# A change to a kernel

A Trainium2 kernel in raw Bass. Each change is traced through the code before it is run; then its result is given, and at the end why.

## The inputs

From the reference program:

~~~python
kernel_name = 'mk_conv_seq_d1_conv_nchw128_b465c2'
~~~

The reference program's inputs, by name, type and shape:

~~~text
x: float32 [32, 128, 28, 28]
L0_conv_conv_w: float32 [8, 128, 128, 3, 3]
L0_conv_conv_b: float32 [8, 128]
L0_conv_ih_w1: float32 [32, 128]
L0_conv_ih_b1: float32 [32]
L0_conv_ih_w2: float32 [384, 32]
L0_conv_ih_b2: float32 [384]
L0_conv_hh_w1: float32 [32, 128]
L0_conv_hh_b1: float32 [32]
L0_conv_hh_w2: float32 [384, 32]
L0_conv_hh_b2: float32 [384]
~~~

## The kernel

This version passes the check below. Parts that the changes do not touch are left out, as marked.

~~~python
import concourse.bass as bass
from concourse import mybir
from contextlib import ExitStack
B, C, H, W, L, R = 32, 128, 28, 28, 8, 32
PIX = H * W
HALF = W // 2
ROW = W + 2
STAGES = 4
ITERS = B + STAGES - 1
# ... lines 10 to 33 stand in the diff
        if task.looped:
            total = total + (task.i - LOOP_FROM) * sum(weight(t) for t in tasks_of(LOOP_FROM))
        else:
# ... lines 37 to 46 stand in the diff
def attending(task):
    return before(task, lambda t: int(t.layer > 0))
def made_before(task, own):
    return 1 + before(task, lambda t: own(t) + int(starts_image(t))) + int(starts_image(task))
# ... lines 51 to 95 stand in the diff
    table, count, per_loop, loop_base = {}, 0, 0, 0
# ... lines 97 to 105 stand in the diff
            per_loop = count - loop_base
    return table, loop_base, per_loop
PASSES, LOOP_BASE, PER_LOOP = pass_table()
def pass_number(kind, task):
    if not task.looped:
        return PASSES[kind, task.i, task.half, task.stage]
# ... lines 112 to 118 stand in the diff
    with ExitStack() as ctx:
        def sb(name, shape, dt=f32):
            return ctx.enter_context(nc.sbuf_tensor(name, shape, dt))
        def ps(name):
# ... lines 123 to 140 stand in the diff
        scratch = hist_all[:, sum(KEEP[:4]):sum(KEEP)].rearrange("p s n -> p (s n)")
        at = 0
        gathered = scratch[:, at:at + TERMS * 128].rearrange("p (t o) -> p t o", t=TERMS)
        middle, outer, half_middle = (scratch[:, at + (TERMS + k) * 128:at + (TERMS + k + 1) * 128] for k in range(3))
        at += (TERMS + 3) * 128
# ... lines 146 to 150 left out
        relu_out = sb("relu_out", [128, 2, H, W])
        x_in = sb("x_in", [128, PIX])
        x_out = sb("x_out", [128, PIX])
        state = sb("state", [128, STAGES, 3, L])
        pix_sum = sb("pix_sum", [128, 2, 1])
        query = sb("query", [128, 2, 1])
        products = sb("products", [128, 2, L])
        neg_max = sb("neg_max", [128, 2, 1])
        weights = sb("weights", [128, 2, L])
        weight_sum = sb("weight_sum", [128, 2, 1])
        inv_sum = sb("inv_sum", [128, 2, 1])
        factors = sb("factors", [128, 2, L])
        pooled_terms = sb("pooled_terms", [128, 2, L])
        pooled = sb("pooled", [128, 2, 1])
# ... lines 165 to 179 left out
        SEQ = 15
        conv_ps = [ps("conv_ps0"), ps("conv_ps1"), ps("conv_ps2")]
        prep_ps = conv_ps[2]
        side_ps = ps("side_ps")
        score_ps = side_ps[:, 0, 0:L]
# ... lines 185 to 194 left out
        w_lo_done = sem("w_lo_done")
# ... lines 196 to 201 left out
        pair_taken = sem("pair_taken")
# ... lines 203 to 205 left out
        w_gathered = sem("w_gathered")
        w_formed = sem("w_formed")
        prep_link = sem("prep_link")
        relu_done = sem("relu_done")
        query_ready = sem("query_ready")
        products_ready = sem("products_ready")
        scores_ready = sem("scores_ready")
        max_ready = sem("max_ready")
        exp_ready = sem("exp_ready")
        pooled_ready = sem("pooled_ready")
        attended = sem("attended")
        state_ready = sem("state_ready")
        link = sem("link")
# ... lines 219 to 224 left out
        pass_done = sem("pass_done")
# ... lines 226 to 230 left out
        out_stored = sem("out_stored")
        block = ctx.enter_context(nc.Block())
        def lane(task):
            return (task.i - task.stage) % STAGES
# ... lines 235 to 241 stand in the diff
        def parities(ap):
# ... lines 243 to 253 stand in the diff
            return feeding(Task(i - 1, 1, 0)) - 1 if not isinstance(i, int) or i else 0
        def image_terms(i):
            return forming(Task(i - 1, 1, 0)) - 1 if not isinstance(i, int) or i else 0
        def last_reader(stage, i, half):
            if half:
# ... lines 259 to 262 left out
        def wait_buffer_free(eng, stage, i, half):
# ... lines 264 to 267 left out
        def _(sp):
# ... lines 269 to 285 left out
            def iteration(i):
                if not isinstance(i, int) or i + 1 < B:
                    sp.wait_ge(operand_ready, image_operand(i) + 1)
                    sp.dma_start(x_in[:, :], x[i + 1].rearrange("c h w -> c (h w)")).then_inc(x_loaded, 16)
                if isinstance(i, int) and i < STAGES - 1:
                    for l in (2 * i + 2, 2 * i + 3):
                        sp.wait_ge(w_transposed, 3 * (l - 1))
                        sp.dma_start(w_raw[:, l % 2, :], conv_w[l].rearrange("o i a b -> o (i a b)")).then_inc(
                            w_loaded[l % 2], 16)
                if not isinstance(i, int) or i >= STAGES - 1:
                    sp.wait_ge(attended, attending(Task(i, 1, STAGES - 1)) + 1)
                    sp.dma_start(out[i - (STAGES - 1)].rearrange("c h w -> c (h w)"), x_out[:, :]).then_inc(
                        out_stored, 16)
# ... lines 299 to 304 left out
            sp.wait_ge(out_stored, 16 * B)
        @block.tensor
        def _(pe):
            pe.wait_ge(ident_set, 2)
            pe.wait_ge(consts_loaded, 16 * 9)
            nc.tensor.transpose(side_ps[:, 0, 2 * R:2 * R + L], conv_bias_raw, identity[0:L, 0:L])
            nc.tensor.transpose(side_ps[:, 0, 0:2 * R], w1_raw, identity[0:2 * R, 0:2 * R]).then_inc(
                setup_transposed, 1)
# ... lines 313 to 322 stand in the diff
                    if n >= 2:
                        pe.wait_ge(w_lo_done, n - 1)
                    for k in range(3):
                        last = nc.tensor.transpose(prep_ps[:, n % 2, k * 128:(k + 1) * 128], raw[:, 3 * r + k, :],
# ... lines 327 to 339 stand in the diff
                    pe.wait_ge(pair_taken, before(u, pairwise) + 1)
                else:
                    pe.wait_ge(sums_ready, before(u, pairwise) + 1)
            def conv(t, first, end):
                if first == end:
                    return
                l, at = t.layer, 0
                hi, lo = op_hi[t.stage], op_lo[t.stage]
                if first == 0:
                    pe.wait_ge(operand_ready, number(t) + 1)
# ... lines 350 to 379 left out
            def scores(t):
                n = attending(t)
                pe.wait_ge(products_ready, n + 1)
                if t.looped or n >= 1:
                    pe.wait_ge(exp_ready, n)
                nc.tensor.matmul(score_ps[:, 0:t.layer], score_ones[:, :], products[:, two(t), 0:t.layer],
                                 start=True, stop=True).then_inc(scores_ready, 1)
            def gate_first(kind, t):
                d, l = pass_number(kind, t), t.layer
                apart(pe, t)
                if kind == "seq":
# ... lines 391 to 397 stand in the diff
                    pe.wait_ge(gates_tanh, d)
                nc.tensor.matmul(hid_ps[0:R, cols], w1[:, 0:R], rhs, start=True, stop=True).then_inc(hid_mm, 1)
            def gate_second(kind, t):
                d, l = pass_number(kind, t), t.layer
                m = l if kind == "seq" else l + 1
                cols = slice(SEQ, SEQ + 1) if kind == "seq" else slice(0, 2 * l)
                pe.wait_ge(hid_relu, d + 1)
                for g in range(GATES):
                    mm = nc.tensor.matmul(gate_ps[:, g, cols], w2[:, g * 128:(g + 1) * 128], hidden[:, m, cols],
                                          start=True, stop=True)
                mm.then_inc(gates_mm, 1)
            def hidden_state(m):
# ... lines 410 to 452 stand in the diff
            nc.scalar.activation(w1[:, :], side_ps[:, 0, 0:2 * R], ACT.Copy).then_inc(setup_copied, 1)
            nc.scalar.activation(conv_bias[:, :], side_ps[:, 0, 2 * R:2 * R + L], ACT.Copy).then_inc(setup_copied, 1)
# ... lines 455 to 459 left out
            def prepare(l):
                for r in range(3):
# ... lines 462 to 474 stand in the diff
            def hidden_state(m):
# ... lines 476 to 492 stand in the diff
                act.wait_ge(max_ready, attending(t) + 1)
                nc.scalar.activation(weights[:, two(t), 0:t.layer], score_ps[:, 0:t.layer], ACT.Exp,
                                     bias=neg_max[:, two(t), :],
                                     accum_out=weight_sum[:, two(t), :]).then_inc(exp_ready, 1)
            def edges(src_odd, src_even):
                nc.scalar.activation(terms[:, 3, :, 0:1], src_odd, ACT.Copy, scale=-1.0)
                nc.scalar.activation(terms[:, 2, :, HALF - 1:HALF], src_even, ACT.Copy, scale=-1.0).then_inc(
                    edges_ready, 1)
            def split_terms(k, stage, i, half):
                act.wait_ge(edges_ready, k + 1)
                act.wait_ge(terms_ready, k + 1)
                wait_buffer_free(act, stage, i, half)
                nc.scalar.activation(op_hi[stage][:, :, :, :], terms[:, :, :, :], ACT.Copy).then_inc(hi_ready, 1)
            def split_image(i):
                n = image_operand(i)
                act.wait_ge(x_loaded, 16 * i + 16)
                if not isinstance(i, int) or i:
                    act.wait_ge(operand_ready, n)
                rows = x_in[:, :].rearrange("p (h w) -> p h w", h=H)
                edges(rows[:, :, 1:2], rows[:, :, W - 2:W - 1])
                split_terms(image_terms(i), 0, i, 0)
            def split(t):
                n, stage = own_operand(t)
                apart(act, t)
                if t.layer:
                    act.wait_ge(attended, attending(t) + 1)
                else:
                    act.wait_ge(relu_done, number(t) + 1)
# ... lines 521 to 527 stand in the diff
                else:
                    wait_buffer_free(act, stage, i, half)
                    nc.scalar.activation(op_hi[stage][:, :, 1:W + 1], src, ACT.Copy).then_inc(hi_ready, 1)
            def take_m1(t):
                act.wait_ge(first_pair_done, before(t, pairwise) + 1)
                nc.scalar.activation(m1[:, :], conv_ps[banks_of(t)[0]][:, 0, 0:H * HALF], ACT.Copy).then_inc(
                    m1_ready, 1)
            def relu(t):
                n = number(t)
                if t.layer == 0:
# ... lines 538 to 593 stand in the diff
            nc.vector.memset(hidden[2 * R:KW, :, :], 1.0).then_inc(consts_set, 1)
            dve.wait_ge(consts_loaded, 16 * 9)
            nc.vector.tensor_scalar(w2[2 * R:KW, 0:256], w2[2 * R:KW, 0:256], 0.5, None, ALU.mult).then_inc(
                consts_set, 1)
# ... lines 598 to 608 stand in the diff
                                                       ALU.mult, ALU.subtract).then_inc(w_formed, 1)
                        src, rows = gathered, slice(r, 3 * TERMS, 3)
                    else:
                        src = prep_ps[:, n % 2, 0:384].rearrange("p (k o) -> p k o", k=3)
                        rows = slice(3 * r, 3 * r + 3)
                    dve.wait_ge(w_hi_done, n + 1)
                    nc.vector.tensor_tensor(w_lo[l][:, rows, :], src, w_hi[l][:, rows, :].bitcast(f32),
                                            ALU.subtract).then_inc(w_lo_done, 1)
            def form(n, odd, even):
                if not isinstance(n, int) or n:
                    dve.wait_ge(operand_ready, n)
                nc.vector.tensor_tensor(terms[:, 0], even, odd, ALU.add)
                nc.vector.tensor_tensor(terms[:, 1], odd, even, ALU.subtract)
                nc.vector.tensor_tensor(terms[:, 2, :, 0:HALF - 1], even[:, :, 1:HALF], even[:, :, 0:HALF - 1],
                                        ALU.subtract)
                nc.vector.tensor_tensor(terms[:, 3, :, 1:HALF], odd[:, :, 0:HALF - 1], odd[:, :, 1:HALF],
                                        ALU.subtract).then_inc(terms_ready, 1)
            def form_image(i):
                dve.wait_ge(x_loaded, 16 * i + 16)
                rows = x_in[:, :].rearrange("p (h w) -> p h w", h=H)
                form(image_operand(i), rows[:, :, 1:W:2], rows[:, :, 0:W:2])
            def rest_terms(n, stage):
                dve.wait_ge(hi_ready, n + 1)
                nc.vector.tensor_tensor(op_lo[stage][:, :, :, :], terms[:, :, :, :],
                                        op_hi[stage][:, :, :, :].bitcast(f32),
                                        ALU.subtract).then_inc(operand_ready, 1)
            def rest(t):
# ... lines 636 to 642 stand in the diff
                nc.vector.tensor_tensor(op_lo[stage][:, :, 1:W + 1], hist[t.layer][:, slot_of(t, t.layer)],
                                        op_hi[stage][:, :, 1:W + 1].bitcast(f32), ALU.subtract).then_inc(
# ... lines 645 to 736 stand in the diff
            pool.wait_ge(ident_set, 1)
            nc.gpsimd.affine_select(out=identity[:, :], in_=identity[:, :], compare_op=ALU.not_equal, fill=1.0,
# ... lines 739 to 742 left out
            def gate_pass(kind, t):
                d, l = pass_number(kind, t), t.layer
                m = l if kind == "seq" else l + 1
                cols = slice(SEQ, SEQ + 1) if kind == "seq" else slice(0, 2 * l)
                pool.wait_ge(gates_tanh, d + 1)
                nc.gpsimd.tensor_tensor(take[:, cols], gate_t[:, 0, cols], gate_t[:, 2, cols], ALU.mult).then_inc(
# ... lines 749 to 768 left out
                else:
                    mine = state[:, lane(t)]
                    nc.gpsimd.tensor_tensor(mine[:, 0:2, 0:l], mine[:, 0:2, 0:l],
                                            factor[:, cols].rearrange("p (a n) -> p a n", a=2), ALU.mult)
                    nc.gpsimd.tensor_tensor(mine[:, 2, 0:l], mine[:, 2, 0:l], factor[:, l:2 * l],
                                            ALU.mult).then_inc(pass_done, 1)
            def append(t):
                n, l, b = number(t), t.layer, two(t)
                mine = state[:, lane(t)]
                apart(pool, t)
                pool.wait_ge(query_ready, n + 1)
                nc.gpsimd.tensor_copy(mine[:, 0, l:l + 1], query[:, b, :])
                nc.gpsimd.tensor_copy(mine[:, 2, l:l + 1], ones16[:, 0:1])
                if l:
                    apart(pool, t)
                    pool.wait_ge(pooled_ready, attending(t) + 1)
                    nc.gpsimd.tensor_tensor(mine[:, 1, l:l + 1], pooled[:, b, :], query[:, b, :],
# ... lines 786 to 804 stand in the diff
    import numpy as np
    import concourse.bacc as bacc
# ... lines 807 to 810 left out
    for name in INPUTS:
        a = np.ascontiguousarray(inputs[name])
        arrays["in_" + name] = a
        args.append(nc.dram_tensor("in_" + name, a.shape, mb.dt.from_np(a.dtype), kind="ExternalInput").ap())
    args.append(nc.dram_tensor("out_0", (B, C, H, W), mb.dt.float32, kind="ExternalOutput").ap())
    conv_seq_kernel(nc, *args)
    return run(nc, [arrays], core_ids=[0]).results[0]["out_0"]
~~~

## The check

Each version is built for the chip and then run in the instruction-level simulator with its race detector on. The run must end, and the outputs must be finite and agree with the reference within bounds. A version can fail by a data race, a semaphore race, a deadlock, NaN or inf, wrong values, a read of memory that it has not written, or a refusal by the build. The simulator fills memory that was never written with NaN and refuses most reads of bytes that still belong to an earlier tile.

## Change 1, to the kernel above

~~~diff
--- before.py
+++ after.py
@@ -10,24 +10,28 @@
 LOOP_FROM, LOOP_TO = STAGES + 1, B - 1
 TAPS = 9
 TERMS = 4
-WINOGRAD = STAGES // 2 * 2
+PAIRWISE = (0, 2)
 GATES = 3
 KW = 2 * R + 2
-KEEP = [STAGES - t // 2 for t in range(L - 1)]
+KEEP = [STAGES + 1 - min(t, 1) - t // 2 for t in range(L - 1)]
+CUTS_DIRECT, CUTS_PAIRS = (3, 15, 48), (3, 15, 33)
+SLOTS = 2 * STAGES
 class Task:
     def __init__(self, i, half, stage):
         self.i, self.half, self.stage = i, half, stage
         self.layer = 2 * stage + half
         self.looped = not isinstance(i, int)
         self.gate_image = not self.looped and i == stage
-def stages_of(i):
-    if not isinstance(i, int):
-        return list(range(STAGES))
-    return [s for s in range(STAGES) if 0 <= i - s < B]
+        self.exists = self.looped or 0 <= i - stage < B
+    def back(self, k):
+        place = STAGES * self.half + self.stage - k
+        return Task(self.i + place // SLOTS, place % SLOTS // STAGES, place % STAGES)
+def slots_of(i):
+    return [Task(i, half, stage) for half in range(2) for stage in range(STAGES)]
 def tasks_of(i):
-    return [Task(i, half, s) for half in range(2) for s in stages_of(i)]
-def same_task(a, b):
-    return a.half == b.half and a.stage == b.stage
+    return [t for t in slots_of(i) if t.exists]
+def existing(task):
+    return task if task.exists and (task.looped or 0 <= task.i < ITERS) else None
 def before(task, weight):
     if task.looped or task.i >= LOOP_FROM:
         total = sum(weight(t) for i in range(LOOP_FROM) for t in tasks_of(i))
@@ -37,10 +41,11 @@
             total += sum(weight(t) for i in range(LOOP_FROM, task.i) for t in tasks_of(i))
     else:
         total = sum(weight(t) for i in range(task.i) for t in tasks_of(i))
-    for t in tasks_of(task.i):
-        if same_task(t, task):
+    for t in slots_of(task.i):
+        if t.half == task.half and t.stage == task.stage:
             break
-        total = total + weight(t)
+        if t.exists:
+            total = total + weight(t)
     return total
 def number(task):
     return before(task, lambda t: 1)
@@ -51,45 +56,30 @@
 def feeding(task):
     return made_before(task, lambda t: int(t.layer < L - 1))
 def forming(task):
-    return made_before(task, lambda t: int(t.layer + 1 < WINOGRAD))
+    return made_before(task, lambda t: int(feeds_pairs(t)))
 def starts_image(task):
     if task.half == 0 or (not task.looped and task.i + 1 >= B):
         return False
     return task.stage == 0
-def following(task):
-    mine = tasks_of(task.i)
-    at = [same_task(t, task) for t in mine].index(True)
-    if at + 1 < len(mine):
-        return mine[at + 1]
-    if not task.looped and task.i + 1 >= ITERS:
-        return None
-    return tasks_of(task.i + 1)[0]
-def preceding(task):
-    mine = tasks_of(task.i)
-    at = [same_task(t, task) for t in mine].index(True)
-    if at:
-        return mine[at - 1]
-    if not task.looped and task.i == 0:
-        return None
-    return tasks_of(task.i - 1)[-1]
-def prepared_in(task):
-    if task is None or task.looped or task.i >= STAGES - 1 or task.half == 0 or task.stage != stages_of(task.i)[0]:
+def prepared_in(slot):
+    if slot.looped or slot.i >= STAGES - 1:
         return ()
-    return 2 * task.i + 2, 2 * task.i + 3
+    if slot.stage == STAGES - 1:
+        return (2 * slot.i + 2 + slot.half,)
+    return (1,) if (slot.i, slot.half, slot.stage) == (0, 0, 1) else ()
 def pairwise(task):
-    return int(task.layer < WINOGRAD)
+    return int(task.stage in PAIRWISE)
+def feeds_pairs(task):
+    return task.layer < L - 1 and (task.layer + 1) // 2 in PAIRWISE
 def banks_of(task):
-    return ((0, 1), (2, 0), (1,), (2,))[task.stage]
-def adjacent(a, b):
-    return a is not None and b is not None and not a.looped and not b.looped and a.i - a.stage == b.i - b.stage
+    return (0, 1) if pairwise(task) else (2,)
 def own_passes(prev):
     if prev is None or not prev.gate_image:
         return []
     return [("seq", prev)] + ([("upd", prev)] if prev.layer else [])
-def ahead_pass(cur, prev, nxt):
-    if adjacent(prev, cur) and not cur.gate_image:
-        return "upd", cur
-    if cur is not None and nxt is not None and nxt.layer and not nxt.gate_image and not adjacent(cur, nxt):
+def ahead_pass(slot):
+    nxt = existing(slot.back(-1))
+    if nxt is not None and nxt.layer and not nxt.gate_image:
         return "upd", nxt
     return None
 def pass_table():
@@ -97,9 +87,9 @@
     for i in range(ITERS):
         if i == LOOP_FROM:
             loop_base = count
-        for t in tasks_of(i):
-            ahead = ahead_pass(t, preceding(t), following(t))
-            for kind, of in own_passes(preceding(t)) + ([ahead] if ahead else []):
+        for slot in slots_of(i):
+            ahead = ahead_pass(slot)
+            for kind, of in own_passes(existing(slot.back(1))) + ([ahead] if ahead else []):
                 table[kind, of.i, of.half, of.stage] = count
                 count += 1
         if i == LOOP_FROM:
@@ -112,7 +102,7 @@
     first = PASSES[kind, LOOP_FROM, task.half, task.stage]
     return first + (task.i - LOOP_FROM) * PER_LOOP
 def dve_links(t):
-    return 1 + t.layer if t.layer else 0
+    return 2 * t.layer
 def conv_seq_kernel(nc, x, conv_w, conv_b, ih_w1, ih_b1, ih_w2, ih_b2, hh_w1, hh_b1, hh_w2, hh_b2, out):
     f32, f32r = mybir.dt.float32, mybir.dt.float32r
     ALU, ACT, AX = mybir.AluOpType, mybir.ActivationFunctionType, mybir.AxisListType
@@ -123,18 +113,17 @@
             return ctx.enter_context(nc.psum_tensor(name, [128, 2, 512], f32))
         def sem(name):
             return ctx.enter_context(nc.semaphore(name))
-        sets = [3 * TERMS if l < WINOGRAD else TAPS for l in range(L)]
+        sets = [3 * TERMS if l // 2 in PAIRWISE else TAPS for l in range(L)]
         w_hi = [sb(f"w_hi{l}", [128, sets[l], 128], f32r) for l in range(L)]
         w_lo = [sb(f"w_lo{l}", [128, sets[l], 128], f32r) for l in range(L)]
         identity = sb("identity", [128, 128])
         conv_bias = sb("conv_bias", [128, L])
-        op_hi = [sb(f"op_hi{b}", [128, TERMS, H, HALF] if 2 * b < WINOGRAD else [128, H, ROW], f32r)
+        op_hi = [sb(f"op_hi{b}", [128, TERMS, H, HALF] if b in PAIRWISE else [128, H, ROW], f32r)
                  for b in range(STAGES)]
-        op_lo = [sb(f"op_lo{b}", [128, TERMS, H, HALF] if 2 * b < WINOGRAD else [128, H, ROW], f32r)
+        op_lo = [sb(f"op_lo{b}", [128, TERMS, H, HALF] if b in PAIRWISE else [128, H, ROW], f32r)
                  for b in range(STAGES)]
         terms = sb("terms", [128, TERMS, H, HALF])
         m1 = sb("m1", [128, H * HALF])
-        sums = sb("sums", [128, 2, H * HALF])
         hist_all = sb("hist_all", [128, sum(KEEP), PIX])
         hist = [hist_all[:, sum(KEEP[:t]):sum(KEEP[:t + 1])].rearrange("p s (h w) -> p s h w", h=H)
                 for t in range(L - 1)]
@@ -235,7 +224,7 @@
         def slot_of(task, t):
             return (task.i - task.stage) % KEEP[t] if KEEP[t] > 1 else 0
         def two(task):
-            return (task.stage if task.looped else number(task)) % 2
+            return task.stage % 2
         def apart(eng, task):
             if task.looped:
                 eng.wait_ge(consts_loaded, 16 * 9)
@@ -243,11 +232,18 @@
             return ap.rearrange("p h (q j) -> p q h j", q=2)
         def walk(body, eng):
             for i in range(LOOP_FROM):
-                body(i)
+                for slot in slots_of(i):
+                    body(slot)
             with eng.Fori(LOOP_FROM, LOOP_TO) as i:
-                body(i)
+                for slot in slots_of(i):
+                    body(slot)
             for i in range(LOOP_TO, ITERS):
-                body(i)
+                for slot in slots_of(i):
+                    body(slot)
+            for slot in slots_of(ITERS)[:3]:
+                body(slot)
+        def pair_rows(l):
+            return 3 * sum(k // 2 in PAIRWISE for k in range(l))
         def own_operand(t):
             return feeding(t), (t.layer + 1) // 2
         def image_operand(i):
@@ -313,10 +309,10 @@
             for g in range(GATES):
                 last = nc.tensor.transpose(side_ps[0:2 * R, 1, g * 128:(g + 1) * 128], w2_raw[:, g, :], identity[:, :])
             last.then_inc(setup_transposed, 1)
-            def prepare(l, prev):
+            def prepare(l, slot):
                 pe.wait_ge(w_loaded[l % 2], 16 * (l // 2 + 1))
-                if prev is not None:
-                    pe.wait_ge(relu_done, number(prev) + 1)
+                if slot is not None and number(slot):
+                    pe.wait_ge(relu_done, number(slot))
                 raw = w_raw[:, l % 2, :].rearrange("o (i k) -> o k i", k=TAPS)
                 for r in range(3):
                     n = 3 * l + r
@@ -327,13 +323,13 @@
                                                    identity[:, :])
                     last.then_inc(w_transposed, 1)
             def wait_bank_free(t, part):
-                pair, u = banks_of(t)[part], preceding(t)
+                pair, u = banks_of(t)[part], t.back(1)
                 if pair == 2 and not t.looped and t.i < STAGES:
-                    pe.wait_ge(w_lo_done, 3 * min(L, 2 * (t.i + 1 + t.half)))
-                while u is not None and pair not in banks_of(u):
-                    u = preceding(u)
-                if u is None:
-                    return
+                    pe.wait_ge(w_lo_done, 3 * min(L, 2 * t.i + 2 + t.half))
+                while pair not in banks_of(u) or not u.exists:
+                    if not u.looped and u.i < 0:
+                        return
+                    u = u.back(1)
                 if not pairwise(u):
                     pe.wait_ge(relu_done, number(u) + 1)
                 elif banks_of(u).index(pair) == 0:
@@ -391,7 +387,7 @@
                     pe.wait_ge(query_ready, number(t) + 1)
                     cols, rhs = slice(SEQ, SEQ + 1), query[:, two(t), :]
                 else:
-                    before_it = Task(t.i if t.half else t.i - 1, 1 - t.half, t.stage if t.half else t.stage - 1)
+                    before_it = t.back(STAGES) if t.half else t.back(STAGES + 1)
                     pe.wait_ge(state_ready, number(before_it) + 1)
                     cols, rhs = slice(0, 2 * l), state[:, lane(t), 0:2, 0:l]
                 if t.looped or d >= 1:
@@ -410,43 +406,42 @@
                 pe.wait_ge(h_ready, m + 1)
                 nc.tensor.matmul(hid_ps[0:2 * R, :], w1[:, :], h_wide[:, :], start=True, stop=True).then_inc(hh_mm, 1)
                 pe.wait_ge(hh_relu, m + 1)
-            def slot(cur, prev, nxt):
-                alone = cur is None or adjacent(prev, cur) or (not cur.looped and cur.i == 1 and cur.half == 0
-                                                               and cur.stage == 0)
-                end = 0 if cur is None else 9 * TERMS if pairwise(cur) else 6 * TAPS
-                cut1, cut2 = (0, 0) if alone else (24, 32) if pairwise(cur) else (22, 40)
-                if not alone:
-                    conv(cur, 0, cut1)
-                for kind, t in own_passes(prev):
+            def step(slot):
+                cur, prev = existing(slot), existing(slot.back(1))
+                own, ahead = own_passes(prev), ahead_pass(slot)
+                if cur is not None:
+                    end = 9 * TERMS if pairwise(cur) else 6 * TAPS
+                    cuts = CUTS_PAIRS if pairwise(cur) else CUTS_DIRECT
+                    if not slot.looped and slot.i < STAGES:
+                        pe.wait_ge(w_lo_done, 3 * (cur.layer + 1))
+                    conv(cur, 0, cuts[0])
+                if ahead and not own:
+                    gate_first(*ahead)
+                if cur is not None:
+                    conv(cur, cuts[0], cuts[1])
+                if ahead and not own:
+                    gate_second(*ahead)
+                if cur is not None:
+                    conv(cur, cuts[1], cuts[2])
+                for kind, t in own:
                     gate_first(kind, t)
                     gate_second(kind, t)
                     if kind == "seq":
                         hidden_state(t.layer + 1)
                 if prev is not None and prev.layer:
                     scores(prev)
-                ahead = ahead_pass(cur, prev, nxt)
-                if ahead:
+                if ahead and own:
                     gate_first(*ahead)
-                if not alone:
-                    conv(cur, cut1, cut2)
-                if ahead:
                     gate_second(*ahead)
                 if cur is not None:
-                    conv(cur, cut2, end)
+                    conv(cur, cuts[2], end)
+                for l in prepared_in(slot):
+                    prepare(l, slot)
             pe.wait_ge(setup_copied, 4)
             pe.wait_ge(consts_set, 6)
             hidden_state(0)
-            for l in (0, 1):
-                prepare(l, None)
-            def iteration(i):
-                if isinstance(i, int) and i < STAGES:
-                    pe.wait_ge(w_lo_done, 6 * (i + 1))
-                for t in tasks_of(i):
-                    for l in prepared_in(t):
-                        prepare(l, preceding(t))
-                    slot(t, preceding(t), following(t))
-            walk(iteration, pe)
-            slot(None, tasks_of(ITERS - 1)[-1], None)
+            prepare(0, None)
+            walk(step, pe)
         @block.scalar
         def _(act):
             act.wait_ge(setup_transposed, 1)
@@ -462,13 +457,13 @@
                     n = 3 * l + r
                     act.wait_ge(w_transposed, n + 1)
                     taps = prep_ps[:, n % 2, 0:384].rearrange("p (k o) -> p k o", k=3)
-                    if l < WINOGRAD:
+                    if l // 2 in PAIRWISE:
                         if n:
                             act.wait_ge(w_lo_done, n)
                         nc.scalar.activation(gathered[:, 2, :], taps[:, 2, :], ACT.Copy)
                         nc.scalar.activation(gathered[:, 3, :], taps[:, 0, :], ACT.Copy)
                         nc.scalar.activation(middle, taps[:, 1, :], ACT.Copy).then_inc(w_gathered, 1)
-                        act.wait_ge(w_formed, n + 1)
+                        act.wait_ge(w_formed, pair_rows(l) + r + 1)
                         nc.scalar.activation(w_hi[l][:, r:3 * TERMS:3, :], gathered, ACT.Copy).then_inc(w_hi_done, 1)
                     else:
                         nc.scalar.activation(w_hi[l][:, 3 * r:3 * r + 3, :], taps, ACT.Copy).then_inc(w_hi_done, 1)
@@ -476,17 +471,22 @@
                 act.wait_ge(hh_mm, m + 1)
                 nc.scalar.activation(hidden[R:2 * R, m, :], hid_ps[R:2 * R, :], ACT.Relu,
                                      bias=b1[R:2 * R, :]).then_inc(hh_relu, 1)
-            def gate_pass(kind, t):
-                d, l = pass_number(kind, t), t.layer
-                m = l if kind == "seq" else l + 1
-                cols = slice(SEQ, SEQ + 1) if kind == "seq" else slice(0, 2 * l)
+            def cols_of(kind, t):
+                return slice(SEQ, SEQ + 1) if kind == "seq" else slice(0, 2 * t.layer)
+            def gate_hidden(kind, t):
+                d, cols = pass_number(kind, t), cols_of(kind, t)
+                m = t.layer if kind == "seq" else t.layer + 1
                 act.wait_ge(hid_mm, d + 1)
                 nc.scalar.activation(hidden[0:R, m, cols], hid_ps[0:R, cols], ACT.Relu,
                                      bias=b1[0:R, :]).then_inc(hid_relu, 1)
+            def gate_tanh(kind, t):
+                d, cols = pass_number(kind, t), cols_of(kind, t)
                 act.wait_ge(gates_mm, d + 1)
                 if t.looped or d >= 1:
                     act.wait_ge(pass_done, d)
                 nc.scalar.activation(gate_t[:, :, cols], gate_ps[:, :, cols], ACT.Tanh).then_inc(gates_tanh, 1)
+            def gate_cell(kind, t):
+                d, cols = pass_number(kind, t), cols_of(kind, t)
                 act.wait_ge(cell_ready, d + 1)
                 nc.scalar.activation(cell_t[:, cols], cell[:, cols], ACT.Tanh, scale=0.25).then_inc(cell_tanh, 1)
             def exponentials(t):
@@ -521,7 +521,7 @@
                 src = hist[t.layer][:, slot_of(t, t.layer) if not t.looped else
                                     (t.i - t.stage + 2 * KEEP[t.layer]) % KEEP[t.layer]]
                 i, half = (t.i, 1) if t.half == 0 else (t.i + 1, 0)
-                if t.layer + 1 < WINOGRAD:
+                if feeds_pairs(t):
                     act.wait_ge(operand_ready, n)
                     edges(src[:, :, 0:1], src[:, :, W - 1:W])
                     split_terms(forming(t), stage, i, half)
@@ -538,56 +538,59 @@
                     apart(act, t)
                 if pairwise(t):
                     act.wait_ge(sums_ready, before(t, pairwise) + 1)
-                    src = sums[:, :, :]
+                    src = parities(relu_out[:, two(t)])
                 else:
                     act.wait_ge(conv_done, n + 1)
-                    src = conv_ps[banks_of(t)[0]][:, :, 0:H * HALF]
-                if t.looped or n >= 2:
-                    act.wait_ge(query_ready, n - 1)
-                    act.wait_ge(attended, attending(preceding(t)))
-                if t.layer == 0 and (t.looped or t.i >= KEEP[0]):
-                    act.wait_ge(attended, attending(t))
+                    src = conv_ps[banks_of(t)[0]][:, :, 0:H * HALF].rearrange("p q (h j) -> p q h j", h=H)
+                if t.looped or number(t.back(1)):
+                    act.wait_ge(query_ready, number(t.back(1)))
+                if t.looped or attending(t.back(1)):
+                    act.wait_ge(attended, attending(t.back(1)))
                 dst = hist[0][:, slot_of(t, 0)] if t.layer == 0 else relu_out[:, two(t)]
-                nc.scalar.activation(parities(dst),
-                                     src.rearrange("p q (h j) -> p q h j", h=H),
-                                     ACT.Relu, bias=conv_bias[:, t.layer:t.layer + 1],
+                nc.scalar.activation(parities(dst), src, ACT.Relu, bias=conv_bias[:, t.layer:t.layer + 1],
                                      accum_out=pix_sum[:, two(t), :]).then_inc(relu_done, 1)
-            def slot(cur, prev, nxt):
-                for kind, t in own_passes(prev):
-                    gate_pass(kind, t)
+            def step(slot):
+                cur, prev, prev2, prev3 = (existing(slot.back(k)) for k in range(4))
+                own, ahead = own_passes(prev), ahead_pass(slot)
+                if ahead and not own:
+                    gate_hidden(*ahead)
+                if prev3 is not None:
+                    if starts_image(prev3):
+                        split_image(prev3.i + 1)
+                    if prev3.layer < L - 1:
+                        split(prev3)
+                if prev2 is not None and prev2.layer:
+                    exponentials(prev2)
+                if ahead and not own:
+                    gate_tanh(*ahead)
+                if prev is not None:
+                    relu(prev)
+                if ahead and not own:
+                    gate_cell(*ahead)
+                for kind, t in own:
+                    gate_hidden(kind, t)
+                    gate_tanh(kind, t)
+                    gate_cell(kind, t)
                     if kind == "seq":
                         hidden_state(t.layer + 1)
-                if prev is not None and prev.layer:
-                    exponentials(prev)
-                ahead = ahead_pass(cur, prev, nxt)
-                if ahead:
-                    gate_pass(*ahead)
-                if prev is not None:
-                    if starts_image(prev):
-                        split_image(prev.i + 1)
-                    if prev.layer < L - 1:
-                        split(prev)
-                if cur is not None:
-                    if pairwise(cur):
-                        take_m1(cur)
-                    relu(cur)
+                if ahead and own:
+                    gate_hidden(*ahead)
+                    gate_tanh(*ahead)
+                    gate_cell(*ahead)
+                if cur is not None and pairwise(cur):
+                    take_m1(cur)
+                for l in prepared_in(slot):
+                    prepare(l)
             act.wait_ge(consts_loaded, 16 * 9)
             act.wait_ge(consts_set, 6)
             hidden_state(0)
-            for l in (0, 1):
-                prepare(l)
+            prepare(0)
             split_image(0)
-            def iteration(i):
-                for t in tasks_of(i):
-                    for l in prepared_in(t):
-                        prepare(l)
-                    slot(t, preceding(t), following(t))
-            walk(iteration, act)
-            slot(None, tasks_of(ITERS - 1)[-1], None)
+            walk(step, act)
         @block.vector
         def _(dve):
             nc.vector.memset(score_ones[:, :], float(C) ** -0.5).then_inc(consts_set, 1)
-            for b in range(WINOGRAD // 2, STAGES):
+            for b in sorted(set(range(STAGES)) - set(PAIRWISE)):
                 for op in (op_hi[b], op_lo[b]):
                     last = nc.vector.memset(op[:, :, 0:ROW:ROW - 1].bitcast(f32), 0.0)
             last.then_inc(consts_set, 1)
@@ -598,11 +601,12 @@
             def prepare(l):
                 for r in range(3):
                     n = 3 * l + r
-                    if l < WINOGRAD:
-                        dve.wait_ge(w_gathered, n + 1)
+                    if l // 2 in PAIRWISE:
+                        g = pair_rows(l) + r
+                        dve.wait_ge(w_gathered, g + 1)
                         nc.vector.tensor_tensor(outer, gathered[:, 2, :], gathered[:, 3, :], ALU.add)
                         nc.vector.tensor_scalar(half_middle, middle, 0.5, None, ALU.mult).then_inc(prep_link, 1)
-                        dve.wait_ge(prep_link, n + 1)
+                        dve.wait_ge(prep_link, g + 1)
                         nc.vector.scalar_tensor_tensor(gathered[:, 0, :], outer, 0.5, half_middle,
                                                        ALU.mult, ALU.add)
                         nc.vector.scalar_tensor_tensor(gathered[:, 1, :], outer, 0.5, half_middle,
@@ -636,7 +640,7 @@
                 if t.layer == L - 1:
                     return
                 n, stage = own_operand(t)
-                if t.layer + 1 < WINOGRAD:
+                if feeds_pairs(t):
                     rest_terms(n, stage)
                     return
                 dve.wait_ge(hi_ready, n + 1)
@@ -645,92 +649,105 @@
                     operand_ready, 1)
             def gather(t):
                 w, (first, second) = before(t, pairwise), banks_of(t)
+                sums = parities(relu_out[:, two(t)])
+                if t.looped or attending(t.back(1)):
+                    dve.wait_ge(attended, attending(t.back(1)))
                 dve.wait_ge(m1_ready, w + 1)
-                m2 = conv_ps[first][:, 1, 0:H * HALF]
-                nc.vector.tensor_tensor(sums[:, 0, :], m1[:, :], m2, ALU.subtract)
-                nc.vector.tensor_tensor(sums[:, 1, :], m1[:, :], m2, ALU.add).then_inc(pair_taken, 1)
+                m1_rows, m2_rows = (ap.rearrange("p (h j) -> p h j", h=H)
+                                    for ap in (m1[:, :], conv_ps[first][:, 1, 0:H * HALF]))
+                nc.vector.tensor_tensor(sums[:, 0], m1_rows, m2_rows, ALU.subtract)
+                nc.vector.tensor_tensor(sums[:, 1], m1_rows, m2_rows, ALU.add).then_inc(pair_taken, 1)
                 dve.wait_ge(pair_taken, w + 1)
                 dve.wait_ge(conv_done, number(t) + 1)
-                nc.vector.tensor_tensor(sums[:, :, :], sums[:, :, :], conv_ps[second][:, :, 0:H * HALF],
+                nc.vector.tensor_tensor(sums, sums,
+                                        conv_ps[second][:, :, 0:H * HALF].rearrange("p q (h j) -> p q h j", h=H),
                                         ALU.add).then_inc(sums_ready, 1)
-            def deferred(t):
-                return t is not None and (t.looped or STAGES - 1 <= t.i < B) and t.layer < L - 1
-            def post(t, prev):
-                n, l, b = number(t), t.layer, two(t)
-                links = before(t, dve_links)
-                if pairwise(t):
-                    gather(t)
-                    if deferred(prev):
-                        rest(prev)
-                for layer in prepared_in(following(t)):
-                    prepare(layer)
+            def make_query(t):
+                n, b = number(t), two(t)
                 dve.wait_ge(relu_done, n + 1)
-                if t.looped or n >= 2:
-                    dve.wait_ge(state_ready, n - 1)
+                if t.looped or number(t.back(1)):
+                    dve.wait_ge(state_ready, number(t.back(1)))
                 nc.vector.tensor_scalar(query[:, b, :], pix_sum[:, b, :], 1.0 / PIX, None, ALU.mult).then_inc(
                     query_ready, 1)
-                if l:
-                    a = attending(t)
-                    dve.wait_ge(query_ready, n + 1)
-                    dve.wait_ge(pass_done, pass_number("upd", t) + 1)
-                    nc.vector.tensor_scalar(products[:, b, 0:l], state[:, lane(t), 0, 0:l], query[:, b, :], None,
-                                            ALU.mult).then_inc(products_ready, 1)
-                if deferred(prev) and not pairwise(t):
-                    rest(prev)
-                if starts_image(t):
-                    form_image(t.i + 1)
-                if l:
-                    dve.wait_ge(scores_ready, a + 1)
-                    nc.vector.tensor_reduce(neg_max[:, b, :], score_ps[:, 0:l], AX.X, ALU.max,
-                                            negate=True).then_inc(max_ready, 1)
-                    dve.wait_ge(exp_ready, a + 1)
-                    nc.vector.reciprocal(inv_sum[:, b, :], weight_sum[:, b, :]).then_inc(link, 1)
-                    dve.wait_ge(link, links + 1)
-                    nc.vector.scalar_tensor_tensor(factors[:, b, 0:l], weights[:, b, 0:l], inv_sum[:, b, :],
-                                                   state[:, lane(t), 2, 0:l], ALU.mult, ALU.mult).then_inc(link, 1)
-                    nc.vector.scalar_tensor_tensor(pooled_terms[:, b, 0:l], weights[:, b, 0:l], inv_sum[:, b, :],
-                                                   state[:, lane(t), 1, 0:l], ALU.mult, ALU.mult,
-                                                   accum_out=pooled[:, b, :]).then_inc(pooled_ready, 1)
-                    dve.wait_ge(link, links + 2)
-                    rows = "p h w -> p (h w)"
-                    acc = relu_out[:, b].rearrange(rows) if l == L - 1 else hist[l][:, slot_of(t, l)].rearrange(rows)
-                    src = relu_out[:, b].rearrange(rows)
-                    for u in range(l if l < L - 1 else l - 1):
+            def multiply_keys(t):
+                n, b = number(t), two(t)
+                dve.wait_ge(query_ready, n + 1)
+                dve.wait_ge(pass_done, pass_number("upd", t) + 1)
+                nc.vector.tensor_scalar(products[:, b, 0:t.layer], state[:, lane(t), 0, 0:t.layer], query[:, b, :],
+                                        None, ALU.mult).then_inc(products_ready, 1)
+            def maximum(t):
+                b = two(t)
+                dve.wait_ge(scores_ready, attending(t) + 1)
+                nc.vector.tensor_reduce(neg_max[:, b, :], score_ps[:, 0:t.layer], AX.X, ALU.max,
+                                        negate=True).then_inc(max_ready, 1)
+            def invert_sum(t):
+                b = two(t)
+                dve.wait_ge(exp_ready, attending(t) + 1)
+                nc.vector.reciprocal(inv_sum[:, b, :], weight_sum[:, b, :]).then_inc(link, 1)
+            def make_factors(t):
+                l, b = t.layer, two(t)
+                dve.wait_ge(link, before(t, dve_links) + 1)
+                nc.vector.scalar_tensor_tensor(factors[:, b, 0:l], weights[:, b, 0:l], inv_sum[:, b, :],
+                                               state[:, lane(t), 2, 0:l], ALU.mult, ALU.mult).then_inc(link, 1)
+                nc.vector.scalar_tensor_tensor(pooled_terms[:, b, 0:l], weights[:, b, 0:l], inv_sum[:, b, :],
+                                               state[:, lane(t), 1, 0:l], ALU.mult, ALU.mult,
+                                               accum_out=pooled[:, b, :]).then_inc(pooled_ready, 1)
+            def attend(t):
+                l, b, links = t.layer, two(t), before(t, dve_links)
+                dve.wait_ge(link, links + 2)
+                for u in range(l):
+                    for q in range(2):
+                        part = slice(q * HALF, (q + 1) * HALF)
+                        acc = relu_out[:, b, :, part] if l == L - 1 else hist[l][:, slot_of(t, l), :, part]
+                        dst = acc
+                        if u:
+                            dve.wait_ge(link, links + 1 + 2 * u + q)
+                        if l == L - 1 and u == l - 1:
+                            if q == 0 and (t.looped or t.i >= STAGES):
+                                dve.wait_ge(out_stored, 16 * (t.i - STAGES + 1))
+                            dst = x_out[:, 1 - q:PIX:2].rearrange("p (h j) -> p h j", h=H)
                         ins = nc.vector.scalar_tensor_tensor(
-                            acc, hist[u][:, slot_of(t, u)].rearrange(rows), factors[:, b, u:u + 1],
-                            src if u == 0 else acc, ALU.mult, ALU.add)
+                            dst, hist[u][:, slot_of(t, u), :, part], factors[:, b, u:u + 1],
+                            relu_out[:, b, :, part] if u == 0 else acc, ALU.mult, ALU.add)
                         if u < l - 1:
                             ins.then_inc(link, 1)
-                            dve.wait_ge(link, links + 3 + u)
-                        else:
+                        elif q:
                             ins.then_inc(attended, 1)
-                    if l == L - 1:
-                        if t.looped or t.i >= STAGES:
-                            dve.wait_ge(out_stored, 16 * (t.i - STAGES + 1))
-                        for q in range(2):
-                            part = slice(q * HALF, (q + 1) * HALF)
-                            ins = nc.vector.scalar_tensor_tensor(
-                                x_out[:, 1 - q:PIX:2].rearrange("p (h j) -> p h j", h=H),
-                                hist[l - 1][:, slot_of(t, l - 1), :, part], factors[:, b, l - 1:l],
-                                relu_out[:, b, :, part], ALU.mult, ALU.add)
-                        ins.then_inc(attended, 1)
-                if starts_image(t):
-                    rest_terms(image_operand(t.i + 1), 0)
-                if l + 1 < WINOGRAD:
-                    if l:
-                        dve.wait_ge(attended, attending(t) + 1)
-                    out_rows = hist[l][:, slot_of(t, l)]
-                    form(own_operand(t)[0], out_rows[:, :, 0:HALF], out_rows[:, :, HALF:W])
-                if not deferred(t):
-                    rest(t)
-            for l in (0, 1):
-                prepare(l)
+            def step(slot):
+                prev, prev2, prev3 = (existing(slot.back(k)) for k in range(1, 4))
+                attends = prev2 is not None and prev2.layer > 0
+                if attends:
+                    maximum(prev2)
+                if prev is not None and pairwise(prev):
+                    gather(prev)
+                if attends:
+                    invert_sum(prev2)
+                if prev3 is not None:
+                    if starts_image(prev3):
+                        rest_terms(image_operand(prev3.i + 1), 0)
+                    rest(prev3)
+                if attends:
+                    make_factors(prev2)
+                if prev is not None:
+                    make_query(prev)
+                    if prev.layer:
+                        multiply_keys(prev)
+                if attends:
+                    attend(prev2)
+                if prev2 is not None:
+                    if starts_image(prev2):
+                        form_image(prev2.i + 1)
+                    if feeds_pairs(prev2):
+                        if attends:
+                            dve.wait_ge(attended, attending(prev2) + 1)
+                        out_rows = hist[prev2.layer][:, slot_of(prev2, prev2.layer)]
+                        form(own_operand(prev2)[0], out_rows[:, :, 0:HALF], out_rows[:, :, HALF:W])
+                for l in prepared_in(slot):
+                    prepare(l)
+            prepare(0)
             form_image(0)
             rest_terms(0, 0)
-            def iteration(i):
-                for t in tasks_of(i):
-                    post(t, preceding(t))
-            walk(iteration, dve)
+            walk(step, dve)
         @block.gpsimd
         def _(pool):
             nc.gpsimd.memset(identity[:, :], 0.0).then_inc(ident_set, 1)
@@ -786,19 +803,15 @@
                                             ALU.add).then_inc(state_ready, 1)
                 else:
                     nc.gpsimd.tensor_copy(mine[:, 1, l:l + 1], query[:, b, :]).then_inc(state_ready, 1)
-            def slot(cur, prev, nxt):
-                for kind, t in own_passes(prev):
+            def step(slot):
+                for kind, t in own_passes(existing(slot.back(1))):
                     gate_pass(kind, t)
-                if prev is not None:
-                    append(prev)
-                ahead = ahead_pass(cur, prev, nxt)
+                ahead = ahead_pass(slot)
                 if ahead:
                     gate_pass(*ahead)
-            def iteration(i):
-                for t in tasks_of(i):
-                    slot(t, preceding(t), following(t))
-            walk(iteration, pool)
-            slot(None, tasks_of(ITERS - 1)[-1], None)
+                if existing(slot.back(2)) is not None:
+                    append(slot.back(2))
+            walk(step, pool)
 INPUTS = ["x", "L0_conv_conv_w", "L0_conv_conv_b", "L0_conv_ih_w1", "L0_conv_ih_b1", "L0_conv_ih_w2",
           "L0_conv_ih_b2", "L0_conv_hh_w1", "L0_conv_hh_b1", "L0_conv_hh_w2", "L0_conv_hh_b2"]
 def kernel(**inputs):
~~~

### Trace

1. Hunks in order.
- Constants: `PAIRWISE = (0, 2)` replaces `WINOGRAD`; `KEEP` becomes [5,4,3,3,2,2,1]; new cuts; `SLOTS = 8`; `Task.back`, `exists`.
- `before` walks `slots_of`; `forming` uses `feeds_pairs`.
- `prepared_in` gives one layer per slot; `banks_of` is (0,1) or (2,); `ahead_pass` takes a slot; `pass_table` follows.
- `dve_links` is `2 * t.layer` (semaphore `link`).
- `w_hi`, `w_lo`, `op_hi`, `op_lo` are sized by `PAIRWISE`; `sums` is removed.
- `two` is `stage % 2`; `walk` adds three tail slots; `pair_rows` is new.
- PE: `prepare`, `wait_bank_free`, `before_it`, `step`.
- ACT: `w_formed` count, gate pass split in three, `relu` reads `relu_out`, `step`.
- DVE: pad memset, `prepare`, `gather` into `relu_out`, `post` split, `attend` in halves, `step`.
- Pool: `append` moves to `slot.back(2)`, after the gate passes.

2. Space. Old `KEEP` is [4,4,3,3,2,2,1], sum 19; the new sum is 20, adding 3136 bytes. `sums` frees 2·392·4 = 3136. Four layers and two stages stay pairwise, so weights and operands keep their total. Net growth is zero.

3. Notation: (i, half, stage). In iteration 0 the existing tasks are A = (0,0,0), layer 0, number 0, and Bt = (0,1,0), layer 1, number 1. In iteration 1: C = (1,0,0) number 2, D = (1,0,1) layer 2 number 3, E = (1,1,0) number 4, F = (1,1,1) layer 3 number 5. A, Bt, D, F are gate images.

4. Slot (0,0,1): `prev` = A, `own` = [seq A]. PE `gate_first` waits `query_ready` 1. ACT runs `relu(prev)` before its own-pass loop; `sums_ready` comes from DVE `gather(A)`, after `take_m1(A)` in slot (0,0,0). DVE `make_query(A)` follows. `prepare(1)` ends the slot on all three engines. No cycle forms here.

5. Operand chain. DVE `form` of A is in slot (0,0,2) and waits `operand_ready` `feeding(A)` = 1, raised by `rest_terms(0, 0)`. ACT `split(A)` and DVE `rest(A)` are in slot (0,0,3), raising it to 2. `conv(Bt)` in slot (0,1,0) waits `number + 1` = 2, which is met. The image for i=1 is formed in (0,1,2) and split in (0,1,3), giving 3 for C. `split(Bt)` follows and gives 4 for D.

6. Does an own "upd" pass wait on a late `append`? Slot (0,1,1): `own` = [seq Bt, upd Bt]. `before_it = t.back(4)` = A. `append(A)` ran in (0,0,2). For upd D in slot (1,0,2), `back(5)`: place 1−5 = −4, giving (0,1,0) = Bt, appended in (0,1,2). For an ahead pass of `nxt` at slot s+1, `before_it` sits at s−3 (appended in slot s−1) or s−4. Pool appends those before reaching the passes of slot s.

7. DVE `multiply_keys(prev)` waits `pass_done` of upd. For a gate image this needs PE's own passes, placed after `conv(cur, cuts[1], cuts[2])`. In slot (1,0,2) `cur` is absent. In slot (0,1,1) it is absent too. In slot (2,0,3), (2,1,3) it is absent. For (3,0,3), the next slot is (3,1,0), which exists and is pairwise. Its conv up to 33 of 36 runs first, on banks 0 and 1, last used by (3,0,2), whose `gather` is in DVE slot (3,0,3). Its operand comes from `rest((3,0,0))` in the same earlier slot. `w_lo_done` 6 is long met. No wait points back.

8. `make_query(t)` waits `state_ready >= number(t.back(1))`, so all appends before t−1, that is t−2. At slot s, t = s−1, so append of s−3, which Pool runs in slot s−1. That needs `pooled_ready` from `make_factors` of s−3 in DVE slot s−1. It is earlier in DVE order, so the wait ends.

9. Buffer parity. With `two = stage % 2`, tasks with the same buffer are at least two slots apart. `number(t.back(1))` counts every existing task up to slot t−2, so `query_ready`, `attended` and `state_ready` guards cover the last user. `gather` writes `relu_out[two(t)]` after `attended >= attending(t.back(1))`. When the earlier user is layer 0, its reader is ACT `relu`; `make_query` of that task waited `relu_done` earlier on DVE, before this `gather`.

10. `neg_max`, `score_ps`. `scores(prev)` waits `exp_ready n`, which covers the previous `exponentials`, itself after `maximum`. `score_ps` is `side_ps[:, 0, 0:L]`. Where `hid_ps` and `gate_ps` lie is in left-out lines. The new order lets `gate_first`/`gate_second` of slot s run on PE while DVE `maximum(prev2)` and ACT `exponentials(prev2)` read `score_ps`. `scores(prev2)` was issued in slot s−1, and `gate_first` waits only `state_ready` of s−3 or s−4 and `gates_tanh d`. Space: three `conv_ps` and `side_ps` of two banks each fill all 8 banks. `score_ps`, `hid_ps` and `gate_ps` are not `ps(...)` among the printed lines, and a fifth such tensor would not fit. So three users share the two `side_ps` banks, unless the left-out lines place them in `conv_ps`.

11. Following step 10. `hid_ps[0:R, cols]` or `gate_ps` shares a bank either with the scores or with the other gate buffer. If hidden and gates share bank 1, the chain `hid_mm`, `hid_relu`, `gates_mm`, `gates_tanh` orders them and bank 0 holds scores alone. If one of them lies in bank 0, the old order protected it differently. There ACT ran `exponentials(prev)` before the ahead `gate_pass`, but PE issued `gate_first(*ahead)` directly after `scores(prev)` without waiting for the readers. A bank shared with `hid_ps` would thus already have had unordered PE writes beside DVE reads. The Trainium skill, "PSUM — Partial Sum Buffer", counts two engines on one bank and quadrant as a collision. The placement is unseen, so this stays open.

12. `attend` links. A task adds 1 + 1 + 2(l−1) = 2l, matching `dve_links`. Counts: `links+1` reciprocal, `links+2` factors, (u,q) raises to links+3+2u+q. Step (u,q) needs (u−1,q), value links+1+2u+q, as written. For the last u only q=1 raises `attended`; q=0 raises nothing.

13. That omission: readers of the q=0 half wait `attended`, raised by the later DVE instruction. The Trainium skill, "PSUM — Partial Sum Buffer", gives the VectorE queue as strict FIFO. The kept `form` and the old `x_out` pair signal on the last instruction only, in the same way, but `gather` now has one more case: `sums[:, 0]` is covered by `pair_taken` on the second write. These rest on the last increment of an in-order queue.

14. History slots. `hist[0]` for image n is written by `relu` of (n,0,0) and last read by `attend` of (n+3,1,3). With 5 slots the next writer is (n+5,0,0), covered by `attended`. `hist[1]`, 4 slots: next written by `attend` of (n+4,1,0), later on DVE. `hist[6]`, 1 slot: written by (i,0,3), read by (i,1,3) and ACT `split`. The next write at (i+1,0,3) follows `rest` and `attend` on DVE; the last reader `attend` is ordered through intervening `link` and `attended` waits.

15. `scratch` is `hist[4..6]`, holding `gathered`, `middle`, `outer`. Layers 4 and 5 are now pairwise and use it. Layer 4 is prepared in slot (1,0,3), layer 5 in (1,1,3). The first write of `hist[4]` is `attend` of (2,0,2), later on DVE than `prepare(5)`, whose `w_hi_done` wait covers ACT's reads. Lines 146 to 150 may place `w_raw` further into `scratch`; they are left out. Layer 7 is prepared in (2,1,3), while `hist[4]` slot 0 is written in DVE slot (2,1,0) and `hist[5]` slot 0 in (3,0,0). `scratch` spans 5·784 = 3920 elements, `gathered` and companions take 896, and `w_raw` needs 2304. `hist[4]` slot 1 (784 to 1568) is first written for image 1 at (3,0,2), after `prepare(7)`.

16. `prep_ps` is bank pair 2. PE `prepare` in slot (1,0,3) waits `relu_done number(slot)` = 4, covering D's `relu`, which ACT runs in (1,0,2). F's conv waits `w_lo_done` 3·min(8, 5) = 15, including layer 4. D waits 12, layer 3, prepared in (0,1,3). SP loads layer 3 after `w_transposed` 6, with no earlier wait that blocks.

17. Weighing. No certain cycle or unguarded access appears in printed lines. The riskiest new access is `gather` writing `relu_out`, closed by its `attended` wait. The residual risks are a bank conflict on `side_ps` and unseen waits in `conv` and `wait_buffer_free`. The forecast is a pass, with a data race next.

Verdict before the run: it passes the check (chance of passing: 57 in 100).

### Result

The version passed the check.

## Why change 1 passed

A near version deadlocked:

~~~text
DeadlockException: Deadlock detected!
simulate(): machine quiescent with 36 timeline(s) still parked — deadlock:
  core 0 I-3817: parked on SemWait { wait: SyncWait { sync_type: semaphore, id: 121, ant_name: Some("w_formed"), wait_mode: sem_ge_imm, wait_value: Some(13), wait_reg: None }, receive_overhead_ns: 8 }
  core 0 I-442: parked on SemWait { wait: SyncWait { sync_type: semaphore, id: 109, ant_name: Some("w_lo_done"), wait_mode: sem_ge_imm, wait_value: Some(13), wait_reg: None }, receive_overhead_ns: 29 }
[cut]
~~~

From that version to this one:

~~~diff
--- before.py
+++ after.py
@@ -243,4 +243,6 @@
             for slot in slots_of(ITERS)[:3]:
                 body(slot)
+        def pair_rows(l):
+            return 3 * sum(k // 2 in PAIRWISE for k in range(l))
         def own_operand(t):
             return feeding(t), (t.layer + 1) // 2
@@ -462,5 +464,5 @@
                         nc.scalar.activation(gathered[:, 3, :], taps[:, 0, :], ACT.Copy)
                         nc.scalar.activation(middle, taps[:, 1, :], ACT.Copy).then_inc(w_gathered, 1)
-                        act.wait_ge(w_formed, n + 1)
+                        act.wait_ge(w_formed, pair_rows(l) + r + 1)
                         nc.scalar.activation(w_hi[l][:, r:3 * TERMS:3, :], gathered, ACT.Copy).then_inc(w_hi_done, 1)
                     else:
@@ -601,8 +603,9 @@
                     n = 3 * l + r
                     if l // 2 in PAIRWISE:
-                        dve.wait_ge(w_gathered, n + 1)
+                        g = pair_rows(l) + r
+                        dve.wait_ge(w_gathered, g + 1)
                         nc.vector.tensor_tensor(outer, gathered[:, 2, :], gathered[:, 3, :], ALU.add)
                         nc.vector.tensor_scalar(half_middle, middle, 0.5, None, ALU.mult).then_inc(prep_link, 1)
-                        dve.wait_ge(prep_link, n + 1)
+                        dve.wait_ge(prep_link, g + 1)
                         nc.vector.scalar_tensor_tensor(gathered[:, 0, :], outer, 0.5, half_middle,
                                                        ALU.mult, ALU.add)
~~~

The easiest place to break is the weight preparation. The rule comes from the code: `w_gathered`, `prep_link` and `w_formed` rise once per row, and only inside `if l // 2 in PAIRWISE`. With `WINOGRAD` = 4 the pairwise layers were 0 to 3 without a gap, so `n = 3 * l + r` equalled the count. With `PAIRWISE = (0, 2)` they are 0, 1, 4 and 5, and layers 2 and 3 add nothing.

`pair_rows(l)` supplies the true count: `pair_rows(4)` = 6 and `pair_rows(5)` = 9. Layer 4, row 0 therefore waits for 7, and the last row waits for 12.

The near version kept `n + 1`, which is 13 at layer 4, row 0. ScalarE's copy of `middle` lifts `w_gathered` only to 7, so VectorE cannot pass its wait for 13, and `w_formed` stays at 6. That matches I-3817, parked on `w_formed` 13. The VectorE wait is not among the printed lines of the message.

`w_lo_done` counts every row and stays at 12. I-442, parked on 13, is likely `pe.wait_ge(w_lo_done, n - 1)` at n = 14. A run on a chip: not run.

The trace in hindsight. The forecast was right, but its reasons miss the main risk. Step 1 lists `pair_rows` and the `w_formed` count, and no step recounts them (7 against 13 at layer 4). Steps 5 to 9, 12, 14 and 16 carried the pass, and their numbers hold.

Step 13 is false in "`gather` now has one more case": the old `gather` already raised `pair_taken` on its second write only. Step 10's "waits only" omits the `consts_loaded` wait of `apart`. Step 7 skips the gate tasks (1,1,1) and (3,1,3).

Steps 10, 11 and 15 rested on left-out placements of `hid_ps`, `gate_ps` and `w_raw`. The pass settles those doubts and step 13's for the simulator, not for the chip.

To carry over. When a change turns a branch condition from a leading range of layers into a set with gaps, recount every semaphore raised inside that branch. The waits on a semaphore raised once per trip, and only inside that branch, must use the number of trips through the branch, checked at the first trip after the gap, not the overall loop index.
